# A change to a kernel

A Trainium2 kernel in raw Bass. Each change is traced through the code before it is run; then its result is given, and at the end why.

## The inputs

From the reference program:

~~~python
kernel_name = 'mk_rec_standalone_d1_rec_r8_9c95ec'
~~~

The reference program's inputs, by name, type and shape:

~~~text
r_keys: float32 [2048, 200, 64]
r_queries: float32 [2048, 1, 64]
r_mask: int32 [2048, 200]
L0_rec_W1: float32 [256, 80]
L0_rec_b1: float32 [80]
L0_rec_alpha1: float32 [80]
L0_rec_g1: float32 [80]
L0_rec_be1: float32 [80]
L0_rec_W2: float32 [80, 40]
L0_rec_b2: float32 [40]
L0_rec_alpha2: float32 [40]
L0_rec_g2: float32 [40]
L0_rec_be2: float32 [40]
L0_rec_W3: float32 [40, 1]
L0_rec_b3: float32 [1]
L0_rec_alpha3: float32 [1]
L0_rec_g3: float32 [1]
L0_rec_be3: float32 [1]
~~~

## The kernel

This version passes the check below.

~~~python
from contextlib import ExitStack
import concourse.bass as bass
from concourse import mybir
F32 = mybir.dt.float32
I32 = mybir.dt.int32
ALU = mybir.AluOpType
ACT = mybir.ActivationFunctionType
P = 128
BATCHES, TOKENS, E = 2048, 200, 64
H1, H2 = 80, 40
EPS = 1e-8
TINY = 2.0 ** -40
BANK = 512
GROUPS = BATCHES // 8
COLS = 4 * TOKENS
RING = 4
BLOCKS = GROUPS // RING
RING_X = 8
BLOCKS_X = GROUPS // RING_X
BY_V = (3, 7)
POOL_B = 400
CUT_B = COLS - POOL_B
PAIRS = RING_X // 2
MAIN = 64
REST = H1 - MAIN
MCOLS = 2 * H1
TILES_C = GROUPS // 2
FULL = 16
FULLS = TILES_C // FULL
RING_C = 4
RING_Y = 8
UNITS = BATCHES // 32
RING_D = 4
RING_K = 8
BLOCKS_D = UNITS // RING_K
UNIT = 2 * 4 * BANK
POOL_C = 240
CUT_C = 2 * COLS - POOL_C
X3_HALF = FULLS * TOKENS
CHUNKS = (96, 104)
CH = max(CHUNKS)
T_A, T_SPREAD, T_VAR, T_ROOT, T_INV, T_NONE = range(4, 16, 2)
K_ID = 0
K_GA = K_ID + P
K_GB = K_GA + P
K_SA = K_GB + P
K_SB = K_SA + H1
K_G2 = K_SB + H1
K_S2 = K_G2 + P
K_G3 = K_S2 + 2 * H2
K_COLS = K_G3 + P
Q_G, Q_BE, Q_AL = 0, 3, 6
Q_B1A, Q_B1B, Q_B2, Q_B3, Q_W3A, Q_W3B = range(9, 15)
Q_W2 = 15
Q_COLS = Q_W2 + H2
def mask_dice_attention(nc, keysT, keysU, queriesT, mask, w1, params, consts, x1_main, x1_rest, x2_dram, out):
    with ExitStack() as ctx:
        def sb(name, shape, dt=F32):
            return ctx.enter_context(nc.sbuf_tensor(name, shape, dt))
        def sem(name):
            return ctx.enter_context(nc.semaphore(name))
        def sems(name, n):
            return [sem(f"{name}{r}") for r in range(n)]
        psum = ctx.enter_context(nc.psum_tensor("psum", [P, 8, BANK], F32))
        con = sb("con", [P, K_COLS])
        par = sb("par", [P, Q_COLS])
        w1s = sb("w1s", [P, 4, H1])
        wA = sb("wA", [P, H1])
        wArest = sb("wArest", [P, 2 * REST])
        wB = sb("wB", [P, MCOLS])
        wD = sb("wD", [P, MCOLS])
        tmp = sb("tmp", [P, 16])
        w2d = sb("w2d", [P, 64])
        w2a = sb("w2a", [P, 64])
        w3z = sb("w3z", [P, 62])
        scale = sb("scale", [P, 3])
        bias = sb("bias", [P, 3])
        beta = sb("beta", [P, 3])
        dd = sb("dd", [P, 3])
        n_x3 = FULLS * 2 * TOKENS
        n_ad = max(RING * (COLS + 4 * MCOLS + COLS) + 2 * 2 * TOKENS + 2 * (GROUPS * 4) + GROUPS,
                   RING_X * 2 * COLS, 4 * UNIT)
        n_bc = RING_Y * 2 * COLS + 3 * n_x3 + 2 * UNIT
        arena_ad = sb("arena_ad", [P, n_ad])
        arena_bc = sb("arena_bc", [P, n_bc])
        def cutter(arena):
            at = [0]
            def cut(n):
                at[0] += n
                return arena[:, at[0] - n:at[0]]
            return cut
        cut = cutter(arena_ad)
        keysA = cut(RING * COLS).rearrange("p (r n) -> p r n", r=RING)
        wM = cut(RING * 4 * MCOLS).rearrange("p (r j m) -> p r j m", r=RING, j=4)
        xMain = cut(RING * COLS).rearrange("p (r n) -> p r n", r=RING)
        xRest = cut(2 * 2 * TOKENS).rearrange("p (r n) -> p r n", r=2)
        qT = cut(GROUPS * 4)
        cMain = cut(GROUPS * 4)
        cRest = cut(GROUPS)
        cut = cutter(arena_bc)
        h1 = cut(RING * 2 * COLS).rearrange("p (r n) -> p r n", r=RING)
        x2 = cut(RING_X * COLS).rearrange("p (r n) -> p r n", r=RING_X)
        x1 = cutter(arena_ad)(RING_X * 2 * COLS).rearrange("p (r n) -> p r n", r=RING_X)
        stMain = cut(6 * 2 * GROUPS)
        stRest = cut(6 * GROUPS // 2)
        cut = cutter(arena_bc)
        x2c = cut(RING_Y * 2 * COLS).rearrange("p (r g n) -> p r g n", r=RING_Y, g=2)
        s3 = cut(n_x3)
        maskI = s3.bitcast(I32)
        x3 = cut(n_x3)
        maskF = cut(n_x3)
        p2 = cut(RING_C * 2 * COLS).rearrange("p (r n) -> p r n", r=RING_C)
        st2 = p2.rearrange("p r n -> p (r n)")[:, 0:12 * GROUPS]
        cut = cutter(arena_bc)
        sT = cut(2 * (BATCHES + 32)).rearrange("p (c n) -> p c n", c=2)
        keysD = [arena_ad[:, n * UNIT:(n + 1) * UNIT] for n in range(4)] + [cut(UNIT), cut(UNIT)]
        at = RING_Y * 2 * COLS + 3 * n_x3
        keysD += [arena_bc[:, at + n * UNIT:at + (n + 1) * UNIT] for n in range(2)]
        keysD = [k.rearrange("p (c t n) -> p c t n", c=2, t=4) for k in keysD]
        oD = arena_bc[:, RING_Y * 2 * COLS + n_x3:][:, 0:2 * RING_D * BANK].rearrange(
            "p (s u n) -> p s u n", s=2, u=RING_D)
        sU = sb("sU", [P, RING_D, 2, 64])
        st3 = sb("st3", [P, 6 * FULLS])
        const_loaded = sem("const_loaded")
        keysA_loaded = sems("keysA_loaded", RING)
        x1main_stored = sems("x1main_stored", RING)
        x1rest_stored = sems("x1rest_stored", 2)
        x1_loaded = sems("x1_loaded", RING_X)
        x2_stored = sems("x2_stored", PAIRS)
        x2c_loaded = sems("x2c_loaded", RING_Y)
        mask_loaded = sem("mask_loaded")
        keysD_loaded = sems("keysD_loaded", RING_K)
        out_stored = sems("out_stored", 2)
        small = sem("small")
        setup_done = sem("setup_done")
        c_ready = sem("c_ready")
        wM_built = sems("wM_built", RING)
        wM_scaled = sems("wM_scaled", RING)
        x1_done = sems("x1_done", RING)
        main_out = sems("main_out", 2)
        rest_out = sems("rest_out", 2)
        st_main_done = sems("st_main_done", RING)
        st_rest_done = sems("st_rest_done", 2)
        stat_in = sem("stat_in")
        stat_sum = sem("stat_sum")
        root_in = sem("root_in")
        root_out = sem("root_out")
        dice_ready = sem("dice_ready")
        p1_ready = sems("p1_ready", RING)
        h1_ready = sems("h1_ready", RING)
        y1_ready = sems("y1_ready", RING)
        x2_done = sems("x2_done", RING)
        x2_out = sems("x2_out", RING)
        st2_done = sems("st2_done", RING)
        p2_ready = sems("p2_ready", RING_C)
        h2_ready = sems("h2_ready", RING_Y)
        y2_ready = sems("y2_ready", RING_Y)
        pool_c = sem("pool_c")
        mask_ready = sem("mask_ready")
        xm_ready = sem("xm_ready")
        x3_done = sems("x3_done", RING_C)
        x3_out = sem("x3_out")
        st3_done = sem("st3_done")
        p3_ready = sem("p3_ready")
        s_ready = sem("s_ready")
        sT_done = sem("sT_done")
        sT_out = sems("sT_out", 2)
        sU_ready = sems("sU_ready", RING_D)
        o_done = sems("o_done", RING_D)
        o_out = sems("o_out", RING_D)
        def wait_reuse(eng, s, n):
            if not (isinstance(n, int) and n == 0):
                eng.wait_ge(s, n)
        block = ctx.enter_context(nc.Block())
        @block.sync
        def _(sp):
            sp.dma_start(con[:, :], consts).then_inc(const_loaded, 16)
            sp.dma_start(par[:, :], params).then_inc(const_loaded, 16)
            w1_v = w1.rearrange("(i e) c -> e i c", i=4)
            for h in range(2):
                sp.dma_start(w1s[64 * h:64 * h + 64, :, :], w1_v).then_inc(const_loaded, 16)
            sp.dma_start(qT, queriesT).then_inc(const_loaded, 16)
            def load_keys(i, r):
                sp.dma_start(keysA[:, r, :], keysT[bass.ds(RING * i + r, 1), :, :]
                             .rearrange("a p n -> (a p) n")).then_inc(keysA_loaded[r], 16)
            def store_x1(i, r):
                sp.wait_ge(main_out[r % 2], 2 * i + (r // 2 + 1))
                sp.dma_start(x1_main[bass.ds(RING * i + r, 1), :, :].rearrange("a p n -> (a p) n"),
                             xMain[:, r, :]).then_inc(x1main_stored[r], 16)
                if r % 2:
                    b = r // 2
                    sp.wait_ge(rest_out[b], i + 1)
                    sp.dma_start(x1_rest[bass.ds(2 * i + b, 1), :, :].rearrange("a p n -> (a p) n"),
                                 xRest[:, b, :]).then_inc(x1rest_stored[b], 16)
            for r in range(RING):
                load_keys(0, r)
            with sp.Fori(1, BLOCKS) as i:
                for r in range(RING):
                    sp.wait_ge(x1_done[r], i)
                    load_keys(i, r)
                    store_x1(i - 1, r)
            for r in range(RING):
                store_x1(BLOCKS - 1, r)
            for r in range(RING):
                sp.wait_ge(x1main_stored[r], 16 * BLOCKS)
            for b in range(2):
                sp.wait_ge(x1rest_stored[b], 16 * BLOCKS)
            for r in range(RING):
                sp.wait_ge(st_main_done[r], BLOCKS)
            for b in range(2):
                sp.wait_ge(st_rest_done[b], BLOCKS)
            def load_x1(i, r):
                sp.dma_start(x1[0:MAIN, r, :].rearrange("c (h n) -> c h n", h=2),
                             x1_main[bass.ds(RING_X * i + r, 1), :, :]
                             .rearrange("a (h c) n -> (a c) h n", h=2)).then_inc(x1_loaded[r], 16)
                g = r % 2
                rest = x1_rest[bass.ds(RING_X // 2 * i + r // 2, 1), :, g * TOKENS:(g + 1) * TOKENS]
                for h in range(2):
                    sp.dma_start(x1[MAIN:H1, r, h * COLS:(h + 1) * COLS].rearrange("c (j t) -> c j t", j=4),
                                 rest.rearrange("a (j h c) t -> h (a c) j t", j=4, h=2)[h]
                                 ).then_inc(x1_loaded[r], 16)
            def blocks_b(i):
                for r in range(RING_X):
                    sp.wait_ge(x2_done[r % RING], 2 * (i - 1) + (r // RING + 1))
                    load_x1(i, r)
            for r in range(RING_X):
                load_x1(0, r)
            with sp.Fori(1, BLOCKS_X) as i:
                blocks_b(i)
            for b in range(PAIRS):
                sp.wait_ge(x2_stored[b], 32 * BLOCKS_X)
            for r in range(RING):
                sp.wait_ge(st2_done[r], BLOCKS)
            sp.dma_start(maskI, mask).then_inc(mask_loaded, 16)
            def load_x2(F, t):
                q = t % RING_Y
                if not (isinstance(F, int) and t < RING_Y):
                    use = (FULL // RING_Y) * F + t // RING_Y
                    sp.wait_ge(h2_ready[q], use)
                    sp.wait_ge(y2_ready[q], use)
                sp.dma_start(x2c[0:2 * H2, q, :, :],
                             x2_dram[bass.ds(2 * (FULL * F + t), 2), :, :].rearrange("g c n -> c g n")
                             ).then_inc(x2c_loaded[q], 16)
            def load_unit(i, r):
                for c, n in enumerate(CHUNKS):
                    sp.dma_start(keysD[r][0:n, c, :, :],
                                 keysU[bass.ds(RING_K * i + r, 1), c * CHUNKS[0]:c * CHUNKS[0] + n, :, :]
                                 .rearrange("a p t n -> (a p) t n")).then_inc(keysD_loaded[r], 16)
            for t in range(RING_Y):
                load_x2(0, t)
            for r in range(4):
                load_unit(0, r)
            for t in range(RING_Y, FULL):
                load_x2(0, t)
            with sp.Fori(1, FULLS) as F:
                for t in range(FULL):
                    load_x2(F, t)
            def store_out(i, s):
                for b in range(8):
                    sp.dma_start(out[bass.ds(RING_D * i, RING_D), :, b, :].rearrange("u t e -> t u e"),
                                 oD[b:b + 97:32, s, :, E * b:E * b + E]).then_inc(out_stored[s], 16)
            def sums_stored(i, s):
                for q in range(RING_D):
                    sp.wait_ge(o_out[q], 2 * i + (s + 1))
                store_out(2 * i + s, s)
            for q in range(RING_C):
                sp.wait_ge(x3_done[q], TILES_C // RING_C)
            for r in range(4, RING_K):
                load_unit(0, r)
            with sp.Fori(1, BLOCKS_D) as i:
                for r in range(RING_K):
                    sp.wait_ge(o_done[r % RING_D], 2 * (i - 1) + (r // RING_D + 1))
                    load_unit(i, r)
                    if r % RING_D == RING_D - 1:
                        sums_stored(i - 1, r // RING_D)
            for s in range(2):
                sums_stored(BLOCKS_D - 1, s)
            for s in range(2):
                sp.wait_ge(out_stored[s], 16 * 8 * BLOCKS_D)
        @block.gpsimd
        def _(pool):
            pool.wait_ge(setup_done, 1)
            def add_wB(i, r):
                pool.wait_ge(wM_scaled[r], i + 1)
                pool.tensor_tensor(wM[:, r, :, :], wM[:, r, :, :],
                                   wB[:, :].unsqueeze(1).broadcast_to([P, 4, MCOLS]),
                                   ALU.add).then_inc(wM_built[r], 1)
            with pool.Fori(0, BLOCKS) as i:
                for r in range(RING):
                    add_wB(i, r)
            def gate1_pool(i, r):
                pool.wait_ge(p1_ready[r % RING], 2 * i + (r // RING + 1))
                y = h1[0:H1, r % RING, :].rearrange("p (h n) -> p h n", h=2)[:, :, CUT_B:]
                pool.tensor_tensor(y, y, x1[0:H1, r, :].rearrange("p (h n) -> p h n", h=2)[:, :, CUT_B:],
                                   ALU.mult).then_inc(y1_ready[r % RING], 1)
            with pool.Fori(0, BLOCKS_X) as i:
                for r in range(RING_X):
                    gate1_pool(i, r)
            beta2 = beta[0:2 * H2, 1:2].broadcast_to([2 * H2, POOL_C])
            pool.wait_ge(mask_loaded, 16)
            pool.tensor_scalar(maskF, maskI, -1.0, 1.0, ALU.mult, ALU.add).then_inc(mask_ready, 1)
            def unmask(F):
                n = bass.ds(2 * TOKENS * F, 2 * TOKENS)
                pool.wait_ge(x3_out, F + 1)
                pool.tensor_tensor(maskF[:, n], maskF[:, n], x3[:, n], ALU.mult).then_inc(xm_ready, 1)
            def gate2_pool(F):
                for t in range(FULL):
                    q = t % RING_C
                    pool.wait_ge(p2_ready[q], (FULL // RING_C) * F + (t // RING_C + 1))
                    y = p2[0:2 * H2, q, CUT_C:]
                    pool.tensor_tensor(y, y, beta2, ALU.add).then_inc(pool_c, 1)
                    pool.wait_ge(pool_c, FULL * F + (t + 1))
                    pool.tensor_tensor(y, y, x2c[0:2 * H2, t % RING_Y, 1, CUT_C - COLS:], ALU.mult
                                       ).then_inc(y2_ready[t % RING_Y], 1)
                    if t == FULL // 2 and not (isinstance(F, int) and F == 0):
                        unmask(F - 1)
            gate2_pool(0)
            pool.wait_ge(mask_ready, 1)
            with pool.Fori(1, FULLS) as F:
                gate2_pool(F)
            unmask(FULLS - 1)
        @block.tensor
        def _(pe):
            pe.wait_ge(setup_done, 1)
            half = GROUPS * 2
            for n in range(2):
                for h in range(2):
                    rows = slice(64 * h, 64 * h + 64)
                    pe.matmul(psum[rows, n, 0:half], wA[rows, 0:MAIN], qT[rows, n * half:(n + 1) * half],
                              start=True, stop=True)
            qj = qT.rearrange("p (g j) -> p j g", j=4)
            for j in range(4):
                last = pe.matmul(psum[32 * j:32 * j + 32, 2, 0:GROUPS], wArest[:, :], qj[:, j, :],
                                 start=True, stop=True)
            last.then_inc(c_ready, 1)
            pe.wait_ge(small, SMALL_C)
            def x1_group(i, r):
                s, b = r % 2, r // 2
                pe.wait_ge(keysA_loaded[r], 16 * i + 16)
                wait_reuse(pe, main_out[s], 2 * i + r // 2)
                if s == 0:
                    wait_reuse(pe, rest_out[b], i)
                pe.wait_ge(wM_built[r], i + 1)
                for j in range(4):
                    c = (j % 2) * TOKENS
                    pe.matmul(psum[:, 2 * s + j // 2, c:c + TOKENS], wM[:, r, j, 0:2 * MAIN],
                              keysA[:, r, j * TOKENS:(j + 1) * TOKENS], start=True, stop=True)
                for j in range(4):
                    last = pe.matmul(psum[32 * j:32 * j + 32, 4 + b, s * TOKENS:(s + 1) * TOKENS],
                                     wM[:, r, j, 2 * MAIN:MCOLS], keysA[:, r, j * TOKENS:(j + 1) * TOKENS],
                                     start=True, stop=True)
                last.then_inc(x1_done[r], 1)
            for r in range(RING):
                x1_group(0, r)
            with pe.Fori(1, BLOCKS) as i:
                for r in range(RING):
                    x1_group(i, r)
            def averages(step, rows, outs):
                pe.wait_ge(stat_in, step)
                for at, m, terms in outs:
                    for n, (k, v) in enumerate(terms):
                        last = pe.matmul(psum[0:m, 6, at:at + 1], con[0:rows, k:k + m], tmp[0:rows, v:v + 1],
                                         start=(n == 0), stop=(n == len(terms) - 1))
                last.then_inc(stat_sum, 1)
            def warm_up():
                for _ in range(4):
                    pe.matmul(psum[:, 7, :], con[:, 0:P], con[:, 0:BANK], start=True, stop=True)
            averages(1, P, [(0, P, ((K_GA, 0),)), (1, P, ((K_GB, 2),))])
            averages(2, P, [(2, H1, ((K_SA, 0), (K_SB, 2))), (3, H1, ((K_SA, T_SPREAD), (K_SB, T_SPREAD + 1)))])
            warm_up()
            pe.wait_ge(dice_ready, 1)
            def x2_group(i, r):
                q = r % RING
                wait_reuse(pe, x2_out[q], 2 * i + r // RING)
                pe.wait_ge(h1_ready[q], 2 * i + (r // RING + 1))
                x = (h1[0:H1, q, :], x1[0:H1, r, :])
                for a in range(2):
                    if a == 1:
                        pe.wait_ge(y1_ready[q], 2 * i + (r // RING + 1))
                    for h in range(2):
                        c = h * COLS + a * (COLS // 2)
                        pe.matmul(psum[64 * h:64 * h + 64, 2 * q + a, 0:COLS // 2], w2d[0:H1, :],
                                  x[0][:, c:c + COLS // 2], start=True, stop=(a == 0))
                for h in range(2):
                    last = pe.matmul(psum[64 * h:64 * h + 64, 2 * q + 1, COLS // 2 - POOL_B:COLS // 2],
                                     w2a[0:H1, :], x[1][:, h * COLS + CUT_B:(h + 1) * COLS],
                                     start=False, stop=True)
                last.then_inc(x2_done[q], 1)
            for r in range(RING_X):
                x2_group(0, r)
            with pe.Fori(1, BLOCKS_X) as i:
                for r in range(RING_X):
                    x2_group(i, r)
            averages(3, P, [(0, P, ((K_G2, 0),))])
            averages(4, P, [(2, 2 * H2, ((K_S2, 0),)), (3, 2 * H2, ((K_S2, T_SPREAD),))])
            warm_up()
            pe.wait_ge(dice_ready, 2)
            def x3_full(F):
                wait_reuse(pe, x3_out, F)
                for t in range(FULL):
                    q = t % RING_C
                    use = (FULL // RING_Y) * F + (t // RING_Y + 1)
                    pe.wait_ge(h2_ready[t % RING_Y], use)
                    for g in range(2):
                        for a in range(2):
                            ct = 2 * g + a
                            c = g * COLS + a * 2 * TOKENS
                            if ct == 3:
                                pe.wait_ge(y2_ready[t % RING_Y], use)
                            last = pe.matmul(psum[32 * ct:32 * ct + 32, 0, 0:2 * TOKENS],
                                             w3z[0:2 * H2, 30 - 2 * t:62 - 2 * t],
                                             p2[0:2 * H2, q, c:c + 2 * TOKENS],
                                             start=(t == 0), stop=(t == FULL - 1))
                    last.then_inc(x3_done[q], 1)
            x3_full(0)
            with pe.Fori(1, FULLS) as F:
                x3_full(F)
            averages(5, P, [(0, P, ((K_G3, 0),))])
            averages(6, P, [(2, P, ((K_G3, 0),)), (3, P, ((K_G3, T_SPREAD),))])
            def turn(n):
                pe.wait_ge(s_ready, n + 1)
                if n >= 2:
                    pe.wait_ge(sT_out[0], n)
                    pe.wait_ge(sT_out[1], n - 1)
                for par_ in range(2):
                    c0 = (2 * n + par_) * TOKENS
                    for c, m in enumerate(CHUNKS):
                        last = pe.transpose(psum[0:m, c + 2 * (n % 2), par_ * P:(par_ + 1) * P],
                                            s3[:, c0:c0 + m], con[:, K_ID:K_ID + P])
                        c0 += m
                last.then_inc(sT_done, 1)
            def unit_sums(i, r):
                q = r % RING_D
                pe.wait_ge(keysD_loaded[r], 32 * i + 32)
                wait_reuse(pe, o_out[q], 2 * i + r // RING_D)
                pe.wait_ge(sU_ready[q], 2 * i + (r // RING_D + 1))
                for c, n in enumerate(CHUNKS):
                    for t in range(4):
                        last = pe.matmul(psum[32 * t:32 * t + 32, 4 + q, :], sU[0:n, q, c, 8 * t:8 * t + 32],
                                         keysD[r][0:n, c, t, :], start=(c == 0), stop=(c == 1))
                last.then_inc(o_done[q], 1)
            for n in range(2):
                turn(n)
            for r in range(RING_D):
                unit_sums(0, r)
            for n in range(2, FULLS):
                turn(n)
            for r in range(RING_D, RING_K):
                unit_sums(0, r)
            with pe.Fori(1, BLOCKS_D) as i:
                for r in range(RING_K):
                    unit_sums(i, r)
        @block.scalar
        def _(act):
            def root(n, rows=P):
                act.wait_ge(root_in, n)
                act.activation(tmp[0:rows, T_ROOT:T_ROOT + 1], tmp[0:rows, T_VAR:T_VAR + 1], ACT.Sqrt
                               ).then_inc(root_out, 1)
            def scale_wD(i, r):
                wait_reuse(act, x1_done[r], i)
                act.wait_ge(setup_done, 1)
                for j in range(4):
                    last = act.activation(wM[:, r, j, :], wD[:, :], ACT.Identity, bias=0.0,
                                          scale=qT[:, bass.ds(4 * RING * i + 4 * r + j, 1)])
                last.then_inc(wM_scaled[r], 1)
            for r in range(RING):
                scale_wD(0, r)
            with act.Fori(1, BLOCKS) as i:
                for r in range(RING):
                    scale_wD(i, r)
            root(1, H1)
            act.wait_ge(dice_ready, 1)
            def sigmoid1(i, r):
                q = r % RING
                act.wait_ge(x1_loaded[r], 48 * i + 48)
                wait_reuse(act, x2_done[q], 2 * i + r // RING)
                act.activation(h1[0:H1, q, :], x1[0:H1, r, :], ACT.Sigmoid, bias=bias[0:H1, 0:1],
                               scale=scale[0:H1, 0:1]).then_inc(p1_ready[q], 1)
            def x2_from_psum(i, r):
                q = r % RING
                act.wait_ge(x2_done[q], 2 * i + (r // RING + 1))
                if not (isinstance(i, int) and i == 0):
                    act.wait_ge(x2_stored[r // 2], 32 * i)
                    act.wait_ge(st2_done[q], 2 * (i - 1) + (r // RING + 1))
                act.activation(x2[:, r, :].rearrange("p (a n) -> p a n", a=2),
                               psum[:, 2 * q:2 * q + 2, 0:COLS // 2], ACT.Identity,
                               bias=par[:, Q_B2:Q_B2 + 1]).then_inc(x2_out[q], 1)
            def store_x2(i, r):
                b, h = r // 2, r % 2
                for g in (2 * b, 2 * b + 1):
                    act.wait_ge(x2_out[g % RING], 2 * i + (g // RING + 1))
                act.dma_start(x2_dram[bass.ds(RING_X * i + 2 * b, 2), h * H2:(h + 1) * H2, :]
                              .rearrange("g c n -> c g n"),
                              x2[64 * h:64 * h + H2, 2 * b:2 * b + 2, :]).then_inc(x2_stored[b], 16)
            def block_b(i):
                first = isinstance(i, int) and i == 0
                for r in range(RING_X):
                    sigmoid1(i, r)
                    if (r - 2) % RING_X not in BY_V and not (first and r < 2):
                        x2_from_psum(i if r >= 2 else i - 1, (r - 2) % RING_X)
                    if not (first and r < 6):
                        store_x2(i if r >= 6 else i - 1, (r - 6) % RING_X)
            block_b(0)
            block_b(1)
            with act.Fori(2, BLOCKS_X) as i:
                block_b(i)
            x2_from_psum(BLOCKS_X - 1, RING_X - 2)
            for r in range(2, RING_X):
                store_x2(BLOCKS_X - 1, r)
            root(2, 2 * H2)
            act.wait_ge(dice_ready, 2)
            def sigmoid2(F):
                for t in range(FULL):
                    q = t % RING_C
                    act.wait_ge(x2c_loaded[t % RING_Y], 16 * ((FULL // RING_Y) * F + (t // RING_Y + 1)))
                    wait_reuse(act, x3_done[q], (FULL // RING_C) * F + t // RING_C)
                    act.activation(p2[0:2 * H2, q, :],
                                   x2c[0:2 * H2, t % RING_Y, :, :].rearrange("p g n -> p (g n)"),
                                   ACT.Sigmoid, bias=bias[0:2 * H2, 1:2], scale=scale[0:2 * H2, 1:2]
                                   ).then_inc(p2_ready[q], 1)
            sigmoid2(0)
            with act.Fori(1, FULLS) as F:
                sigmoid2(F)
            root(3)
            act.wait_ge(dice_ready, 3)
            act.wait_ge(mask_ready, 1)
            def sigmoid3(n):
                part = slice(2 * TOKENS * n, 2 * TOKENS * (n + 1))
                act.activation(s3[:, part], x3[:, part], ACT.Sigmoid, bias=bias[:, 2:3], scale=scale[:, 2:3]
                               ).then_inc(p3_ready, 1)
            def turned(n):
                m = CHUNKS[1]
                act.wait_ge(sT_done, n + 1)
                act.copy(sT[0:m, 1, 2 * P * n:2 * P * (n + 1)], psum[0:m, 1 + 2 * (n % 2), 0:2 * P]
                         ).then_inc(sT_out[1], 1)
            def unit_scores(i, r):
                q = r % RING_D
                wait_reuse(act, o_done[q], 2 * i + r // RING_D)
                act.wait_ge(dice_ready, 3)
                for c, n in enumerate(CHUNKS):
                    last = act.copy(sU[0:n, q, c, 0:56], sT[0:n, c, bass.ds(32 * (RING_K * i + r), 56)])
                last.then_inc(sU_ready[q], 1)
            for n in range(4):
                sigmoid3(n)
            for n in range(2):
                turned(n)
            act.wait_ge(sT_out[0], 1 + 2)
            act.wait_ge(sT_out[1], 2)
            for r in range(RING_D):
                unit_scores(0, r)
            for n in range(4, FULLS):
                sigmoid3(n)
            for n in range(2, FULLS):
                turned(n)
            act.wait_ge(sT_out[0], 1 + FULLS)
            act.wait_ge(sT_out[1], FULLS)
            for r in range(RING_D, RING_K):
                unit_scores(0, r)
            with act.Fori(1, BLOCKS_D) as i:
                for r in range(RING_K):
                    unit_scores(i, r)
        @block.vector
        def _(v):
            steps = [0]
            def link(ins):
                steps[0] += 1
                ins.then_inc(small, 1)
                v.wait_ge(small, steps[0])
            def col(k, rows=P):
                return tmp[0:rows, k:k + 1]
            v.wait_ge(const_loaded, 80)
            for t in (wB, wD, wArest, w2d, w2a, w3z, tmp):
                link(v.memset(t[:, :], 0.0))
            link(v.tensor_tensor(wA[:, :], w1s[:, 0, :], w1s[:, 2, :], ALU.add))
            for h in range(2):
                rows, main, at = slice(64 * h, 64 * h + 64), MAIN * h, REST * h
                link(v.tensor_copy(wArest[rows, at:at + REST], wA[rows, MAIN:H1]))
                for a, b, n in ((main, 0, MAIN), (2 * MAIN + at, MAIN, REST)):
                    link(v.tensor_tensor(wB[rows, a:a + n], w1s[rows, 1, b:b + n], w1s[rows, 2, b:b + n],
                                         ALU.subtract))
                    link(v.tensor_copy(wD[rows, a:a + n], w1s[rows, 3, b:b + n]))
            alpha, t3 = par[:, Q_AL:Q_AL + 3], tmp[:, 0:3]
            link(v.tensor_scalar(dd[:, :], alpha, -1.0, 1.0, ALU.mult, ALU.add))
            link(v.tensor_scalar(t3, dd[:, :], 0.0, TINY, ALU.is_equal, ALU.mult))
            link(v.tensor_tensor(dd[:, :], dd[:, :], t3, ALU.add))
            link(v.reciprocal(t3, dd[:, :]))
            link(v.tensor_tensor(beta[:, :], t3, alpha, ALU.mult))
            for w, by in ((w2d, dd[0:H1, 0:1]), (w2a, par[0:H1, Q_AL:Q_AL + 1])):
                link(v.tensor_scalar(w[0:H1, 0:H2], par[0:H1, Q_W2:Q_W2 + H2], by, None, ALU.mult))
            link(v.tensor_scalar(w3z[0:2 * H2, 30:32], par[0:2 * H2, Q_W3A:Q_W3A + 2], dd[0:2 * H2, 1:2],
                                 None, ALU.mult))
            v.memset(tmp[:, T_NONE:T_NONE + 1], 0.0).then_inc(setup_done, 1)
            v.wait_ge(c_ready, 1)
            link(v.tensor_scalar(cMain.rearrange("p (a n) -> p a n", a=2), psum[:, 0:2, 0:2 * GROUPS],
                                 par[:, Q_B1A:Q_B1A + 1], None, ALU.add))
            link(v.tensor_scalar(cRest, psum[:, 2, 0:GROUPS], par[:, Q_B1B:Q_B1B + 1], None, ALU.add))
            assert steps[0] == SMALL_C
            def stats_main(i, r):
                v.wait_ge(main_out[r % 2], 2 * i + (r // 2 + 1))
                for a in range(2):
                    last = v.bn_stats(stMain[:, bass.ds(12 * (RING * i + r) + 6 * a, 6)],
                                      xMain[:, r, a * 2 * TOKENS:(a + 1) * 2 * TOKENS])
                last.then_inc(st_main_done[r], 1)
            def block_a(i):
                for r in range(RING):
                    s, b = r % 2, r // 2
                    wait_reuse(v, x1main_stored[r], 16 * i)
                    wait_reuse(v, st_main_done[r], i)
                    v.wait_ge(x1_done[r], i + 1)
                    c = cMain[:, bass.ds(4 * (RING * i + r), 4)].rearrange("p (a j) -> p a j", a=2)
                    v.tensor_tensor(xMain[:, r, :].rearrange("p (a j t) -> p a j t", a=2, j=2),
                                    psum[:, 2 * s:2 * s + 2, 0:2 * TOKENS].rearrange("p a (j t) -> p a j t", j=2),
                                    c.unsqueeze(3).broadcast_to([P, 2, 2, TOKENS]),
                                    ALU.add).then_inc(main_out[s], 1)
                    if s == 1:
                        wait_reuse(v, x1rest_stored[b], 16 * i)
                        wait_reuse(v, st_rest_done[b], i)
                        c = cRest[:, bass.ds(RING * i + 2 * b, 2)]
                        v.tensor_tensor(xRest[:, b, :].rearrange("p (g t) -> p g t", g=2),
                                        psum[:, 4 + b, 0:2 * TOKENS].rearrange("p (g t) -> p g t", g=2),
                                        c.unsqueeze(2).broadcast_to([P, 2, TOKENS]),
                                        ALU.add).then_inc(rest_out[b], 1)
                    if r:
                        stats_main(i, r - 1)
                stats_main(i, RING - 1)
                for b in range(2):
                    v.wait_ge(rest_out[b], i + 1)
                    v.bn_stats(stRest[:, bass.ds(12 * i + 6 * b, 6)], xRest[:, b, :]
                               ).then_inc(st_rest_done[b], 1)
            block_a(0)
            with v.Fori(1, BLOCKS) as i:
                block_a(i)
            def signal(s):
                v.memset(tmp[:, T_NONE:T_NONE + 1], 0.0).then_inc(s, 1)
            def dice(layer, parts, rows):
                means = tmp[:, 0:2 * parts].rearrange("p (w k) -> p k w", k=2)
                dev, spread = tmp[:, T_A:T_A + parts], tmp[:, T_SPREAD:T_SPREAD + parts]
                signal(stat_in)
                v.wait_ge(stat_sum, 2 * layer - 1)
                link(v.tensor_tensor(dev, means[:, 0, :], psum[:, 6, 0:parts], ALU.subtract))
                link(v.tensor_tensor(dev, dev, dev, ALU.mult))
                link(v.tensor_tensor(spread, dev, means[:, 1, :], ALU.add))
                signal(stat_in)
                v.wait_ge(stat_sum, 2 * layer)
                a, var, root, inv = (tmp[0:rows, at:at + 1] for at in (T_A, T_VAR, T_ROOT, T_INV))
                mean = psum[0:rows, 6, 2:3]
                sc, bi = scale[0:rows, layer - 1:layer], bias[0:rows, layer - 1:layer]
                link(v.tensor_scalar(var, psum[0:rows, 6, 3:4], EPS, None, ALU.add))
                signal(root_in)
                v.wait_ge(root_out, layer)
                link(v.reciprocal(inv, root))
                link(v.tensor_tensor(a, inv, inv, ALU.mult))
                link(v.scalar_tensor_tensor(out=a, in0=a, scalar=-0.5, in1=var, op0=ALU.mult, op1=ALU.mult))
                link(v.scalar_tensor_tensor(out=a, in0=a, scalar=1.5, in1=inv, op0=ALU.add, op1=ALU.mult))
                link(v.tensor_tensor(sc, a, par[0:rows, Q_G + layer - 1:Q_G + layer], ALU.mult))
                link(v.tensor_tensor(a, mean, sc, ALU.mult))
                link(v.tensor_tensor(bi, par[0:rows, Q_BE + layer - 1:Q_BE + layer], a, ALU.subtract))
                signal(dice_ready)
            for r in range(RING):
                v.wait_ge(st_main_done[r], BLOCKS)
            for b in range(2):
                v.wait_ge(st_rest_done[b], BLOCKS)
            link(v.bn_aggr(tmp[:, 0:2], stMain))
            link(v.bn_aggr(tmp[:, 2:4], stRest))
            dice(1, 2, H1)
            def gate1(i, r):
                q = r % RING
                v.wait_ge(p1_ready[q], 2 * i + (r // RING + 1))
                p = h1[0:H1, q, :].rearrange("p (h n) -> p h n", h=2)[:, :, 0:CUT_B]
                x = x1[0:H1, r, :].rearrange("p (h n) -> p h n", h=2)[:, :, 0:CUT_B]
                v.scalar_tensor_tensor(out=p, in0=p, scalar=beta[0:H1, 0:1], in1=x, op0=ALU.add, op1=ALU.mult
                                       ).then_inc(h1_ready[q], 1)
            def x2_by_v(i, r):
                q = r % RING
                v.wait_ge(x2_done[q], 2 * i + (r // RING + 1))
                if not (isinstance(i, int) and i == 0):
                    v.wait_ge(x2_stored[r // 2], 32 * i)
                    v.wait_ge(st2_done[q], 2 * (i - 1) + (r // RING + 1))
                v.tensor_scalar(x2[:, r, :].rearrange("p (a n) -> p a n", a=2),
                                psum[:, 2 * q:2 * q + 2, 0:COLS // 2], par[:, Q_B2:Q_B2 + 1], None, ALU.add
                                ).then_inc(x2_out[q], 1)
            def stats_x2(i, r):
                q = r % RING
                v.wait_ge(x2_out[q], 2 * i + (r // RING + 1))
                for a in range(2):
                    last = v.bn_stats(st2[:, bass.ds(12 * (RING_X * i + r) + 6 * a, 6)],
                                      x2[:, r, a * 2 * TOKENS:(a + 1) * 2 * TOKENS])
                last.then_inc(st2_done[q], 1)
            def block_b(i):
                for r in range(RING_X):
                    gate1(i, r)
                    for back, step in ((2, x2_by_v), (3, stats_x2)):
                        before = (r - back) % RING_X
                        if step is x2_by_v and before not in BY_V:
                            continue
                        if r >= back:
                            step(i, before)
                        elif not (isinstance(i, int) and i == 0):
                            step(i - 1, before)
            block_b(0)
            block_b(1)
            with v.Fori(2, BLOCKS_X) as i:
                block_b(i)
            x2_by_v(BLOCKS_X - 1, RING_X - 1)
            for r in (RING_X - 3, RING_X - 2, RING_X - 1):
                stats_x2(BLOCKS_X - 1, r)
            for r in range(RING):
                v.wait_ge(st2_done[r], BLOCKS)
            link(v.bn_aggr(tmp[:, 0:2], st2))
            dice(2, 1, 2 * H2)
            def stats_x3(F):
                v.wait_ge(x3_out, F + 1)
                v.bn_stats(st3[:, bass.ds(6 * F, 6)], x3[:, bass.ds(2 * TOKENS * F, 2 * TOKENS)]
                           ).then_inc(st3_done, 1)
            def gate2(F):
                for t in range(FULL):
                    q = t % RING_C
                    v.wait_ge(p2_ready[q], (FULL // RING_C) * F + (t // RING_C + 1))
                    v.scalar_tensor_tensor(out=p2[0:2 * H2, q, 0:CUT_C], in0=p2[0:2 * H2, q, 0:CUT_C],
                                           scalar=beta[0:2 * H2, 1:2],
                                           in1=x2c[0:2 * H2, t % RING_Y, :, :].rearrange("p g n -> p (g n)")[:, 0:CUT_C],
                                           op0=ALU.add, op1=ALU.mult).then_inc(h2_ready[t % RING_Y], 1)
                    if t == FULL // 2 and not (isinstance(F, int) and F == 0):
                        stats_x3(F - 1)
                v.wait_ge(x3_done[(FULL - 1) % RING_C], (FULL // RING_C) * F + FULL // RING_C)
                v.tensor_scalar(x3[:, bass.ds(2 * TOKENS * F, 2 * TOKENS)], psum[:, 0, 0:2 * TOKENS],
                                par[:, Q_B3:Q_B3 + 1], None, ALU.add).then_inc(x3_out, 1)
            gate2(0)
            with v.Fori(1, FULLS) as F:
                gate2(F)
            stats_x3(FULLS - 1)
            v.wait_ge(st3_done, FULLS)
            link(v.bn_aggr(tmp[:, 0:2], st3[:, :]))
            dice(3, 1, P)
            def scores(n):
                part = slice(2 * TOKENS * n, 2 * TOKENS * (n + 1))
                v.wait_ge(p3_ready, n + 1)
                v.wait_ge(xm_ready, n + 1)
                v.scalar_tensor_tensor(out=s3[:, part], in0=s3[:, part], scalar=beta[:, 2:3], in1=maskF[:, part],
                                       op0=ALU.add, op1=ALU.mult).then_inc(s_ready, 1)
            def turned(n):
                m = CHUNKS[0]
                v.wait_ge(sT_done, n + 1)
                v.tensor_copy(sT[0:m, 0, 2 * P * n:2 * P * (n + 1)], psum[0:m, 2 * (n % 2), 0:2 * P]
                              ).then_inc(sT_out[0], 1)
            v.memset(sT[:, :, BATCHES:BATCHES + 32], 0.0).then_inc(sT_out[0], 1)
            for n in range(2):
                scores(n)
            for n in range(2):
                turned(n)
            for n in range(2, FULLS):
                scores(n)
            def sums_out(i2, s):
                for r in range(RING_D):
                    if r == 0:
                        wait_reuse(v, out_stored[s], 16 * 8 * i2)
                    v.wait_ge(o_done[r], 2 * i2 + (s + 1))
                    v.tensor_scalar(oD[:, s, r, :], psum[:, 4 + r, :], dd[:, 2:3], None, ALU.mult
                                    ).then_inc(o_out[r], 1)
            for s in range(2):
                sums_out(0, s)
                if s == 0:
                    for n in range(2, FULLS):
                        turned(n)
            with v.Fori(1, BLOCKS_D) as i2:
                for s in range(2):
                    sums_out(i2, s)
SMALL_C = 28
def kernel(**inputs):
    import numpy as np
    import concourse.bacc as bacc
    from concourse.bass_utils import run_bass_kernel_spmd as run
    f32 = np.float32
    a = {k: np.asarray(v) for k, v in inputs.items()}
    w = {k[len("L0_rec_"):]: v for k, v in a.items() if k.startswith("L0_rec_")}
    keys, queries, mask = a["r_keys"], a["r_queries"], a["r_mask"]
    keysT = np.ascontiguousarray(keys.reshape(GROUPS, 2, 4, TOKENS, E).transpose(0, 1, 4, 2, 3)
                                 ).reshape(GROUPS, P, COLS)
    queriesT = np.ascontiguousarray(queries.reshape(GROUPS, 2, 4, E).transpose(1, 3, 0, 2)).reshape(P, 4 * GROUPS)
    order = (8, 16, 2, 2, 2, 2)
    keysU = np.ascontiguousarray(
        keys.reshape(*order, TOKENS, E).transpose(0, 5, 2, 4, 1, 3, 6, 7)
        .reshape(UNITS, 4, 8, TOKENS, E).transpose(0, 3, 1, 2, 4)).reshape(UNITS, TOKENS, 4, BANK)
    maskU = np.ascontiguousarray(mask.reshape(*order, TOKENS).transpose(2, 4, 1, 3, 0, 5, 6)
                                 ).reshape(P, FULLS * 2 * TOKENS)
    par = np.zeros((P, Q_COLS), f32)
    for at, name in ((Q_G, "g"), (Q_BE, "be"), (Q_AL, "alpha")):
        par[:H1, at] = w[name + "1"]
        par[:2 * H2, at + 1] = np.tile(w[name + "2"], 2)
        par[:, at + 2] = np.tile(w[name + "3"], P)
    par[:, Q_B1A], par[:, Q_B1B] = np.tile(w["b1"][:MAIN], 2), np.tile(w["b1"][MAIN:], 8)
    par[:, Q_B3] = np.tile(w["b3"], P)
    for h in range(2):
        par[64 * h:64 * h + H2, Q_B2] = w["b2"]
        par[H2 * h:H2 * h + H2, Q_W3A + h] = w["W3"][:, 0]
    par[:H1, Q_W2:] = w["W2"]
    con = np.zeros((P, K_COLS), f32)
    p = np.arange(P)
    chA, chB = p % MAIN, MAIN + p % REST
    ch2 = np.where(p % 64 < H2, p % 64, -1 - p)
    con[:, K_ID:K_ID + P] = np.eye(P)
    con[:, K_GA:K_GA + P] = (chA[:, None] == chA) / 2
    con[:, K_GB:K_GB + P] = (chB[:, None] == chB) / 8
    con[:, K_SA:K_SA + H1] = (chA[:, None] == np.arange(H1)) / 2
    con[:, K_SB:K_SB + H1] = (chB[:, None] == np.arange(H1)) / 8
    con[:, K_G2:K_G2 + P] = (ch2[:, None] == ch2) / 2
    con[:, K_S2:K_S2 + 2 * H2] = (ch2[:, None] == np.arange(2 * H2) % H2) / 2
    con[:, K_G3:K_G3 + P] = 1 / P
    nc = bacc.Bacc("TRN2", target_bir_lowering=False, num_devices=1)
    arrays, args = {}, []
    for name, x in (("keysT", keysT), ("keysU", keysU), ("queriesT", queriesT), ("mask", maskU),
                    ("w1", w["W1"]), ("params", par), ("consts", con)):
        arrays[name] = np.ascontiguousarray(x)
        args.append(nc.dram_tensor(name, x.shape, mybir.dt.from_np(x.dtype), kind="ExternalInput").ap())
    args.append(nc.dram_tensor("x1_main", (GROUPS, P, COLS), F32, kind="Internal").ap())
    args.append(nc.dram_tensor("x1_rest", (GROUPS // 2, P, 2 * TOKENS), F32, kind="Internal").ap())
    args.append(nc.dram_tensor("x2_dram", (GROUPS, 2 * H2, COLS), F32, kind="Internal").ap())
    args.append(nc.dram_tensor("out", (UNITS, 4, 8, E), F32, kind="ExternalOutput").ap())
    mask_dice_attention(nc, *args)
    got = run(nc, [arrays], core_ids=[0]).results[0]["out"]
    return np.ascontiguousarray(got.reshape(8, 2, 2, 2, 16, 2, E).transpose(0, 4, 2, 5, 3, 1, 6)
                                ).reshape(BATCHES, 1, E)
~~~

## The check

Each version is built for the chip and then run in the instruction-level simulator with its race detector on. The run must end, and the outputs must be finite and agree with the reference within bounds. A version can fail by a data race, a semaphore race, a deadlock, NaN or inf, wrong values, a read of memory that it has not written, or a refusal by the build. The simulator fills memory that was never written with NaN and refuses most reads of bytes that still belong to an earlier tile.

## Change 1, to the kernel above

~~~diff
--- before.py
+++ after.py
@@ -231,10 +231,9 @@
                 sp.wait_ge(x2_stored[b], 32 * BLOCKS_X)
             for r in range(RING):
                 sp.wait_ge(st2_done[r], BLOCKS)
-            sp.dma_start(maskI, mask).then_inc(mask_loaded, 16)
             def load_x2(F, t):
                 q = t % RING_Y
-                if not (isinstance(F, int) and t < RING_Y):
+                if not (isinstance(F, int) and F == 0 and t < RING_Y):
                     use = (FULL // RING_Y) * F + t // RING_Y
                     sp.wait_ge(h2_ready[q], use)
                     sp.wait_ge(y2_ready[q], use)
@@ -246,13 +245,14 @@
                     sp.dma_start(keysD[r][0:n, c, :, :],
                                  keysU[bass.ds(RING_K * i + r, 1), c * CHUNKS[0]:c * CHUNKS[0] + n, :, :]
                                  .rearrange("a p t n -> (a p) t n")).then_inc(keysD_loaded[r], 16)
-            for t in range(RING_Y):
-                load_x2(0, t)
-            for r in range(4):
-                load_unit(0, r)
-            for t in range(RING_Y, FULL):
-                load_x2(0, t)
-            with sp.Fori(1, FULLS) as F:
+            for F in range(4):
+                for t in range(FULL):
+                    load_x2(F, t)
+                    if F == 0 and t == RING_Y - 1:
+                        sp.dma_start(maskI, mask).then_inc(mask_loaded, 16)
+                    if t == FULL * 3 // 4:
+                        load_unit(0, F)
+            with sp.Fori(4, FULLS) as F:
                 for t in range(FULL):
                     load_x2(F, t)
             def store_out(i, s):
@@ -263,10 +263,9 @@
                 for q in range(RING_D):
                     sp.wait_ge(o_out[q], 2 * i + (s + 1))
                 store_out(2 * i + s, s)
-            for q in range(RING_C):
-                sp.wait_ge(x3_done[q], TILES_C // RING_C)
-            for r in range(4, RING_K):
-                load_unit(0, r)
+            for n, q in ((4, RING_Y - 3), (5, RING_Y - 1), (6, RING_Y - 1), (7, RING_Y - 1)):
+                sp.wait_ge(x3_done[q % RING_C], TILES_C // RING_C)
+                load_unit(0, n)
             with sp.Fori(1, BLOCKS_D) as i:
                 for r in range(RING_K):
                     sp.wait_ge(o_done[r % RING_D], 2 * (i - 1) + (r // RING_D + 1))
@@ -297,8 +296,6 @@
                 for r in range(RING_X):
                     gate1_pool(i, r)
             beta2 = beta[0:2 * H2, 1:2].broadcast_to([2 * H2, POOL_C])
-            pool.wait_ge(mask_loaded, 16)
-            pool.tensor_scalar(maskF, maskI, -1.0, 1.0, ALU.mult, ALU.add).then_inc(mask_ready, 1)
             def unmask(F):
                 n = bass.ds(2 * TOKENS * F, 2 * TOKENS)
                 pool.wait_ge(x3_out, F + 1)
@@ -315,6 +312,8 @@
                     if t == FULL // 2 and not (isinstance(F, int) and F == 0):
                         unmask(F - 1)
             gate2_pool(0)
+            pool.wait_ge(mask_loaded, 16)
+            pool.tensor_scalar(maskF, maskI, -1.0, 1.0, ALU.mult, ALU.add).then_inc(mask_ready, 1)
             pool.wait_ge(mask_ready, 1)
             with pool.Fori(1, FULLS) as F:
                 gate2_pool(F)
@@ -395,8 +394,9 @@
             averages(4, P, [(2, 2 * H2, ((K_S2, 0),)), (3, 2 * H2, ((K_S2, T_SPREAD),))])
             warm_up()
             pe.wait_ge(dice_ready, 2)
-            def x3_full(F):
-                wait_reuse(pe, x3_out, F)
+            def x3_bank(F, bank):
+                if not (isinstance(F, int) and F < 2):
+                    pe.wait_ge(x3_out, F - 1)
                 for t in range(FULL):
                     q = t % RING_C
                     use = (FULL // RING_Y) * F + (t // RING_Y + 1)
@@ -407,14 +407,16 @@
                             c = g * COLS + a * 2 * TOKENS
                             if ct == 3:
                                 pe.wait_ge(y2_ready[t % RING_Y], use)
-                            last = pe.matmul(psum[32 * ct:32 * ct + 32, 0, 0:2 * TOKENS],
+                            last = pe.matmul(psum[32 * ct:32 * ct + 32, bank, 0:2 * TOKENS],
                                              w3z[0:2 * H2, 30 - 2 * t:62 - 2 * t],
                                              p2[0:2 * H2, q, c:c + 2 * TOKENS],
                                              start=(t == 0), stop=(t == FULL - 1))
                     last.then_inc(x3_done[q], 1)
-            x3_full(0)
-            with pe.Fori(1, FULLS) as F:
-                x3_full(F)
+            for bank in range(2):
+                x3_bank(bank, bank)
+            with pe.Fori(1, FULLS // 2) as F2:
+                for bank in range(2):
+                    x3_bank(2 * F2 + bank, bank)
             averages(5, P, [(0, P, ((K_G3, 0),))])
             averages(6, P, [(2, P, ((K_G3, 0),)), (3, P, ((K_G3, T_SPREAD),))])
             def turn(n):
@@ -712,7 +714,11 @@
                 v.wait_ge(x3_out, F + 1)
                 v.bn_stats(st3[:, bass.ds(6 * F, 6)], x3[:, bass.ds(2 * TOKENS * F, 2 * TOKENS)]
                            ).then_inc(st3_done, 1)
-            def gate2(F):
+            def x3_from_psum(F, bank):
+                v.wait_ge(x3_done[RING_C - 1], (FULL // RING_C) * (F + 1))
+                v.tensor_scalar(x3[:, bass.ds(2 * TOKENS * F, 2 * TOKENS)], psum[:, bank, 0:2 * TOKENS],
+                                par[:, Q_B3:Q_B3 + 1], None, ALU.add).then_inc(x3_out, 1)
+            def gate2(F, bank):
                 for t in range(FULL):
                     q = t % RING_C
                     v.wait_ge(p2_ready[q], (FULL // RING_C) * F + (t // RING_C + 1))
@@ -720,14 +726,17 @@
                                            scalar=beta[0:2 * H2, 1:2],
                                            in1=x2c[0:2 * H2, t % RING_Y, :, :].rearrange("p g n -> p (g n)")[:, 0:CUT_C],
                                            op0=ALU.add, op1=ALU.mult).then_inc(h2_ready[t % RING_Y], 1)
-                    if t == FULL // 2 and not (isinstance(F, int) and F == 0):
-                        stats_x3(F - 1)
-                v.wait_ge(x3_done[(FULL - 1) % RING_C], (FULL // RING_C) * F + FULL // RING_C)
-                v.tensor_scalar(x3[:, bass.ds(2 * TOKENS * F, 2 * TOKENS)], psum[:, 0, 0:2 * TOKENS],
-                                par[:, Q_B3:Q_B3 + 1], None, ALU.add).then_inc(x3_out, 1)
-            gate2(0)
-            with v.Fori(1, FULLS) as F:
-                gate2(F)
+                    if not (isinstance(F, int) and F == 0):
+                        if t == 2:
+                            x3_from_psum(F - 1, 1 - bank)
+                        if t == 4:
+                            stats_x3(F - 1)
+            for bank in range(2):
+                gate2(bank, bank)
+            with v.Fori(1, FULLS // 2) as F2:
+                for bank in range(2):
+                    gate2(2 * F2 + bank, bank)
+            x3_from_psum(FULLS - 1, 1)
             stats_x3(FULLS - 1)
             v.wait_ge(st3_done, FULLS)
             link(v.bn_aggr(tmp[:, 0:2], st3[:, :]))
~~~

### Trace

1. The hunks, in order.
- Sync: the mask DMA into `maskI` moves; `load_x2` gains `F == 0` in its skip test.
- Sync: F = 0..3 is unrolled, with the mask DMA after t = 7 of F = 0 and `load_unit(0, F)` at t = 12; `Fori(4, FULLS)` follows.
- Sync: units 4 to 7 wait on `x3_done[1]` or `x3_done[3]` instead of all four.
- Pool: the mask conversion moves behind `gate2_pool(0)`.
- PE: `x3_bank(F, bank)` alternates PSUM banks 0 and 1, and its reuse wait becomes `x3_out >= F - 1`.
- Vector: `x3_from_psum` leaves the end of `gate2` for t = 2 of the next F; `stats_x3` moves to t = 4; the loop becomes F2 = 1..3 with two banks, and a tail evacuates F = 7.

2. Columns of `arena_bc`. `x2c` is 0..12800 (slot q at 1600q), `s3`/`maskI` 12800..16000, `x3` 16000..19200, `maskF` 19200..22400, `p2` 22400..28800 (slot q at 22400 + 1600q). `sT` is 0..4160, `keysD[4]` 4160..8256, `keysD[5]` 8256..12352, `keysD[6]` 22400..26496, `keysD[7]` 26496..30592. `n_bc` = 12800 + 9600 + 8192 = 30592, so nothing runs past the end. In phase B, `stMain` and `stRest` lie at 12800..16640.

3. Does the later mask DMA hit live data? `maskI` overlays `stMain` and part of `stRest`, which `bn_aggr` read before `dice(1, ...)`. Sync has waited for `st2_done`, whose increments on vector follow those linked reads. `s3` is next written by `sigmoid3`, after `act.wait_ge(mask_ready, 1)`. The move creates no new overlap.

4. Do the unrolled loads keep slot reuse safe? F = 0, t = 0..7 skip the wait; F = 0, t = 8 waits for 1; F = 1, t = 0 gives `use` = 2, which F = 0, t = 8 satisfies; F = 3, t = 15 gives 7; F = 7, t = 15 gives 15. Without the added `F == 0`, F = 1..3 would have skipped waits. Each wait covers vector (`h2_ready`) and pool (`y2_ready`). The activation reading the slot precedes both through `p2_ready`. Reuse is ordered.

5. `load_unit(0, F)` for F = 0..3 fills `keysD[0..3]`, `arena_ad` 0..16384. Phase B's `x1` there (0..12800) was read by ACT, vector, pool and PE. `st2_done` at `BLOCKS` follows every `x2_done`, and PE's final matmuls waited on `h1_ready` and `y1_ready` and read `x1` themselves, so all these readers have finished. The phase A buffers are older still. Each slot gets two DMAs, 32 in all, matching `32 * i + 32`.

6. Are fewer waits enough for units 4 to 7? `keysD[4]` touches slots 2 to 5, the last at 8000..8256. The wait is `x3_done[1] >= 32`. Semaphore 1 counts t = 1, 5, 9, 13, four per F, so 32 is F = 7, t = 13, whose x2c slot is 5. PE waited on `h2_ready` and `y2_ready` for t = 10..13 before reaching that increment, so ACT, vector and pool have finished slots 2 to 5; the DMAs that filled them were seen by ACT. t = 14, 15 use slots 6 and 7, outside the range.

7. `keysD[5]` touches slots 5, 6, 7, and `x3_done[3] >= 32` is F = 7, t = 15. `keysD[6]` and `keysD[7]` overwrite `p2`, which the matmuls themselves read. Can the t = 15 increment precede a t = 14 read? The Trainium skill's page "TensorE: Matmul & The Clock Gate" states that matmuls start and end in program order, so one increment on the last suffices. Vector's evacuation also relies on `x3_done[3]` for all sixteen. All p2 slots are free.

8. Pool: does the conversion come before its first use? `gate2_pool(0)` runs no `unmask`, because F is the integer 0. Then come `mask_loaded`, the `tensor_scalar` on SBUF operands, and `pool.wait_ge(mask_ready, 1)`; `unmask(0)` comes at F = 1, t = 8. `maskF` has a writer before its reader, and the wait orders pool's cores.

9. PE banks. F = 0 goes to bank 0 and F = 1 to bank 1 with no wait; F = 2 waits for `x3_out >= 1`, F = 3 for 2, F = 7 for 6. Evacuation k raises `x3_out` to k + 1, so F - 1 means F - 2 has left the same bank. Was bank 1 free at first use? Phase B's q = 0 used banks 0 and 1; its last evacuation raised `x2_out`, then the statistics, then `dice_ready` 2, which PE awaits. `averages` uses bank 6 and `warm_up` bank 7.

10. Vector banks. `gate2(1, 1)` evacuates F = 0 from `1 - bank` = 0 after `x3_done[3] >= 4`; F = 2 evacuates 1 from bank 1 after 8; F = 7 evacuates 6 from bank 0 after 28; the tail takes 7 from bank 1 after 32. Does PE write a bank being read? While vector reads F - 1, PE may be in F, on the other bank; F + 1, in the same bank, needs `x3_out >= F`. The page "PSUM — Partial Sum Buffer" in the Trainium skill counts a collision per bank and quadrant, so these accesses are apart. Each quadrant and bank still has one `start` at t = 0, hence no accumulation group clears another.

11. Deadlock? At F, t = 2 vector waits for PE to finish F - 1. That needs vector's own h2 for F - 1, already issued, and pool's y2 for F - 1. Pool's block at F - 1, t = 8 needs `x3_out >= F - 1`, given by vector at F - 1, t = 2. ACT filling p2 waits only on PE's `x3_done`. Sync's loads for F, t = 0..2 need y2 of F - 1, t = 8..10; pool passes t = 8 by the same argument. At F = 1 pool may pause for the mask, whose DMA was issued after eight loads with no dependency. No cycle remains.

12. Data to `x3` consumers: `stats_x3(F - 1)` waits `x3_out >= F`, as does pool's `unmask(F - 1)`. The tail raises 8 before `stats_x3(7)`. Loop values are linear, `2 * F2 + bank` with F2 = 1..3, giving F = 2..7; slices end at column 3200. `turn(0)` rewrites banks 0 and 1 after `s_ready`, behind the final evacuation through `x3_out`, statistics and dice. Every touched semaphore keeps one incrementing engine and its totals.

13. Weighing: no fault survives. The riskiest new access is the overwrite of x2c slots 2 to 5 by `keysD[4]` while t = 14, 15 still run; it is closed by `sp.wait_ge(x3_done[q % RING_C], TILES_C // RING_C)` with q = 5. The alternating bank is closed by `pe.wait_ge(x3_out, F - 1)`. The version is expected to pass.

Verdict before the run: it passes the check (chance of passing: 93 in 100).

### Result

The version passed the check.

## Why change 1 passed

A near version failed with a data race:

~~~text
RaceCondition: Single-core race (core 0)
WRITE(arena_bc) without proper synchronization with prior op READ(arena_bc) which is Activation instruction #1739, but this WRITE is only synchronized with Activation instructions through #1738. The current op is SDMA packets on HWDGE queue of SP (qSPDynamicHW) engines 0,1,2,3,4,5,6,7,8,9,10,11,12,13,14,15 (#1432 on engine 0).
Prior Instruction I-2400 : ACT Activation wait:S[x3_done0]>=2 out=[dt.float32@arena_bc_set+22400:[[30592, 80], [1, 1600]]] in=[dt.float32@arena_bc_set:[[30592, 80], [1, 1600]], dt.float32@bias_set+1:[[3, 80], [1, 1]], dt.float32@scale_set+1:[[3, 80], [1, 1]], 0] func=ActivationFunctionType.Sigmoid  update:S[p2_ready0]++1
[cut]
~~~

From that version to this one (the hunks that bear on the fault; 4 others are left out):

~~~diff
--- before.py
+++ after.py
@@ -234,5 +234,5 @@
             def load_x2(F, t):
                 q = t % RING_Y
-                if not (isinstance(F, int) and t < RING_Y):
+                if not (isinstance(F, int) and F == 0 and t < RING_Y):
                     use = (FULL // RING_Y) * F + t // RING_Y
                     sp.wait_ge(h2_ready[q], use)
~~~

The easiest place to break was the unrolled `for F in range(4)` calling `load_x2(F, t)`. There F is a Python integer for trips 1, 2 and 3 too. The passing kernel's test `isinstance(F, int) and t < RING_Y` meant "first trip" only because its sole integer F was 0; the later trips ran under `sp.Fori(1, FULLS)`. The added `F == 0` keeps the skip to the first eight loads, so F = 1, t = 0 waits for `h2_ready[0]` and `y2_ready[0]` to reach 2.

The near version has the old test, and its message fits. The read is a Sigmoid from `arena_bc` column 0 (x2c slot 0) to column 22400 (p2 slot 0), waiting `S[x3_done0]>=2`, which is F = 0, t = 8. The SP DMA is likely the F = 1, t = 0 load of that slot. Sync's latest waits, for F = 0, t = 15, cover the read of t = 7. That matches "only synchronized with Activation instructions through #1738" against #1739.

The rule, that a write must be ordered after earlier reads of its bytes, comes from the message. The bank hunks touch no x2c load. They hold because `pe.wait_ge(x3_out, F - 1)` frees a bank before its reuse. On a chip the skipped wait would likely let a load overwrite x2c before the Sigmoid reads it; not run.

The trace in hindsight. The forecast was right. Step 4 decided it: it computed `use` = 2 for F = 1, t = 0 and said that without `F == 0` the trips F = 1..3 would skip waits, which is the near version's fault.

Step 11 is false in "ACT filling p2 waits only on PE's `x3_done`". `sigmoid2` also has `act.wait_ge(x2c_loaded[t % RING_Y], ...)`. The step's next sentence traces sync's loads, so its finding of no cycle stands.

The pass settles, for the simulator, the alternating banks and the earlier unit loads of steps 6, 7, 9 and 10. No chip run is shown.

To carry over. When a hardware loop is partly unrolled in Python, check each `isinstance(F, int)` test that stood for "first trip": the unrolled trips are integers as well and may skip the waits that guard slot reuse.
